# A change to a kernel

A Trainium2 kernel in raw Bass. Each change is traced through the code before it is run; then its result is given, and at the end why.

## The inputs

From the reference program:

~~~python
kernel_name = 'mk_conv_attn_hybrid_d4_conv_nhwc128_r4_1b296e'
~~~

The reference program's inputs, by name, type and shape:

~~~text
x: float32 [16, 56, 56, 32]
L0_conv_w_qkv: float32 [32, 384]
L0_conv_pos_emb: float32 [13, 13]
L0_conv_w_out: float32 [128, 32]
L0_conv_b_out: float32 [32]
L1_conv_router: float32 [64, 10, 32]
L1_conv_bo_time: float32 [32]
L1_conv_bo_send: float32 [32]
L1_conv_bo_recv: float32 [32]
L1_conv_g1: float32 [32]
L1_conv_be1: float32 [32]
L1_conv_g2: float32 [32]
L1_conv_be2: float32 [32]
L1_conv_g3: float32 [32]
L1_conv_be3: float32 [32]
L1_conv_g4: float32 [32]
L1_conv_be4: float32 [32]
L1_conv_W1a: float32 [32, 128]
L1_conv_b1a: float32 [128]
L1_conv_W2a: float32 [128, 32]
L1_conv_b2a: float32 [32]
L1_conv_W1b: float32 [32, 128]
L1_conv_b1b: float32 [128]
L1_conv_W2b: float32 [128, 32]
L1_conv_b2b: float32 [32]
L2_attn_W_Q: float32 [32, 32]
L2_attn_W_K: float32 [32, 32]
L2_attn_W_V: float32 [32, 32]
L2_ffn_gate_w: float32 [16, 32]
L2_ffn_gate_b: float32 [16]
L2_ffn_weight1: float32 [16, 33, 128]
L2_ffn_weight2: float32 [16, 129, 32]
L3_attn_Wq: float32 [32, 32]
L3_attn_Wk: float32 [32, 32]
L3_attn_Wv: float32 [32, 32]
L3_ffn_gate_w: float32 [16, 32]
L3_ffn_gate_b: float32 [16]
L3_ffn_weight1: float32 [16, 33, 128]
L3_ffn_weight2: float32 [16, 129, 32]
~~~

## The kernel

This version passes the check below. Parts that the changes do not touch are left out, as marked.

~~~python
from contextlib import ExitStack
import concourse.bass as bass
from concourse import mybir
from concourse.alu_op_type import AluOpType as ALU
class Shared:
    pass
F32, BF16, I32 = mybir.dt.float32, mybir.dt.bfloat16, mybir.dt.int32
ACT = mybir.ActivationFunctionType
AX = mybir.AxisListType
P = 128
C = 32
S = 56 * 56
NT = -(-S // P)
LAST = S - (NT - 1) * P
NEG = -1e30
def make_constants(nc, ctx):
    def sb(name, shape, dt):
        return ctx.enter_context(nc.sbuf_tensor(name, shape, dt))
    k = Shared()
    k.ident = sb("ident", [P, P], F32)
# ... lines 21 to 25 left out
    with nc.Block() as block:
        @block.gpsimd
        def _(pool):
# ... lines 29 to 45 left out
            nc.gpsimd.tensor_copy(k.ident_bf[:], k.ident[:]).then_inc(made, 1)
# ... lines 47 to 50 left out
def token_stats(nc, m, eps, tag):
# ... lines 52 to 54 left out
    with ExitStack() as ctx:
        def sem(name):
            return ctx.enter_context(nc.semaphore(f"{tag}_{name}"))
# ... lines 58 to 66 left out
        with nc.Block() as block:
            @block.vector
            def _(dve):
                def sum_squares(g):
                    dve.wait_ge(squared, g + 1)
                    nc.vector.tensor_reduce(var[:, g * W:(g + 1) * W], sq[:, g % 2], AX.X,
                                            ALU.add).then_inc(var_summed, 1)
                for g in range(NG):
                    nc.vector.tensor_reduce(mean[g], tok[g], AX.X, ALU.add).then_inc(summed, 1)
                    dve.wait_ge(summed, g + 1)
                    nc.vector.tensor_scalar(mean[g], mean[g], 1.0 / C, None, ALU.mult).then_inc(scaled, 1)
# ... lines 78 to 86 left out
                nc.vector.tensor_scalar(var[:], var[:], 1.0 / C, eps, ALU.mult, ALU.add).then_inc(var_scaled, 1)
                dve.wait_ge(rooted, 1)
                nc.vector.reciprocal(m.rstd[:, 0:m.NB, :].rearrange("p b t -> p (b t)"), sd[:]).then_inc(pad_done, 1)
                nc.vector.memset(m.mean[:, m.NB, :], 0.0).then_inc(pad_done, 1)
                nc.vector.memset(m.rstd[:, m.NB, :], 1.0).then_inc(pad_done, 1)
                dve.wait_ge(pad_done, 3)
            @block.scalar
            def _(act):
                for g in range(NG):
                    act.wait_ge(centred, g + 1)
                    if g >= 2:
                        act.wait_ge(var_summed, g - 1)
                    nc.scalar.activation(sq[:, g % 2], cent[:, g % 2], ACT.Square).then_inc(squared, 1)
                act.wait_ge(var_scaled, 1)
                nc.scalar.activation(sd[:], var[:], ACT.Sqrt).then_inc(rooted, 1)
def causal_attention(nc, m, k, wq, wk, wv, tag):
    NB = m.NB
    QB = 512
    NJ = -(-S // QB)
    QT = QB // P
    TAIL = NJ - 1
    LT = NT - 1
    def rows(t):
        return P if t < LT else LAST
    def width(j):
        return QB if j < TAIL else LAST
    def q_tiles(j):
        return QT if j < TAIL else 1
# ... lines 115 to 122 left out
        return [("b01", j, 0), ("b23", j, 0)] + [("c", j, n) for n in range(0, QT * j, 2)]
    SU = [x for j in range(NJ) for x in score_units(j)]
    MU = [x for j in range(NJ) for x in max_units(j)]
    NS, NM = len(SU), len(MU)
    s_begin = [next(i for i, x in enumerate(SU) if x[1] == j) for j in range(NJ)]
# ... lines 128 to 135 stand in the diff
    RING, RE = 3, 11
    assert (NS + NM) % RING == 0 and (S_AHEAD + M_AHEAD) % RING == 0 and NS % RE == 0
    TURN_S = [(x, 0) for x in SU[S_AHEAD:]] + [(x, 1) for x in SU[:S_AHEAD]]
    TURN_M = [(x, 0) for x in MU[M_AHEAD:]] + [(x, 1) for x in MU[:M_AHEAD]]
    BATCH = []
# ... lines 141 to 145 left out
    at_step = [[] for _ in range(NS)]
    for b in BATCH:
        i = max(b[2] - 3, 0)
        at_step[i].append(("pv",) + b)
        if b[2] == s_end[b[0]]:
# ... lines 151 to 158 stand in the diff
    TURN = []
    done_s = 0
    for p in range(NS + NM):
        if (p + 1) * NS // (NS + NM) > done_s:
            TURN.append(("S", done_s, p % RING))
            TURN += at_step[done_s]
# ... lines 165 to 171 stand in the diff
        PRO += [("vT", f, 1), ("q", f, 1)]
        fresh = [("M", n) for n in range(m_begin[f], m_end[f]) if n < M_AHEAD] if f < 4 else []
        if f == 6:
            fresh = [("M", n) for n in range(m_begin[4], M_AHEAD)]
        if f == 2:
            fresh = [("S", n) for n in range(s_begin[0], s_end[0])] + fresh
        if f == 3:
            fresh = [("S", n) for n in range(s_begin[1], s_end[1])] + fresh
# ... lines 180 to 191 stand in the diff
        for x in entries:
            at[x] = dict(seen)
            kind = MOVES[x[0]]
            seen[kind] += x[3] - x[2] if x[0] == "pv" else 1
# ... lines 196 to 210 stand in the diff
            return [(n, 0, QB, 0, 0), (n + 1, 0, QB, 1, 0)]
        if kind == "d1":
            return [(QT * j, 0, QB, 0, 0), (QT * j + 1, P, QB, 1, 0)]
        if kind == "d2":
            return [(QT * j + 2, 2 * P, QB, 0, 0), (QT * j + 3, 3 * P, QB, 0, 2 * P)]
# ... lines 216 to 219 left out
    with ExitStack() as ctx:
        def sb(name, shape, dt=F32):
            return ctx.enter_context(nc.sbuf_tensor(f"{tag}_{name}", shape, dt))
        def pb(name, shape, dt=F32):
            return ctx.enter_context(nc.psum_tensor(f"{tag}_{name}", shape, dt))
        def sem(name):
            return ctx.enter_context(nc.semaphore(f"{tag}_{name}"))
        V = sb("v", [P, 2, NT, C])
        RES = sb("res", [P, NT, C])
        VT = sb("vT", [P, 2, S])
        QT_ = sb("qT", [P, 2, S])
        E = sb("e", [P, RE, 2 * QB])
# ... lines 232 to 238 stand in the diff
        A = sb("A", [C, QT, C])
        WF = sb("wf", [P, C + 1])
        WQ, WK, WV = sb("wq", [C, C]), sb("wk", [C, C]), sb("wv", [C, C])
        WQB, WKB = sb("wqb", [C, C]), sb("wkb", [C, C])
        R = [pb(f"r{i}", [P, 2 * QB]) for i in range(RING)]
        ACC = pb("acc", [P, QB])
        MI = pb("mi", [P, QB])
        w_in, w_mm, w_out = sem("w_in"), sem("w_mm"), sem("w_out")
        with nc.Block() as block:
            @block.sync
            def _(sp):
                sp.dma_start(WQ[:], wq).then_inc(w_in, 16)
                sp.dma_start(WK[:], wk).then_inc(w_in, 16)
                sp.dma_start(WV[:], wv).then_inc(w_in, 16)
            @block.tensor
            def _(pe):
                pe.wait_ge(w_in, 48)
                b = k.basis[:, 0:C]
                nc.tensor.matmul(MI[0:C, 0:C], WQ[:], b, start=True, stop=True).then_inc(w_mm, 1)
                pe.wait_ge(w_out, 1)
                nc.tensor.matmul(MI[0:C, 0:C], WK[:], b, start=True, stop=True).then_inc(w_mm, 1)
                pe.wait_ge(w_out, 2)
                nc.tensor.matmul(MI[0:C, 0:C], WQB[:], WKB[:], start=True, stop=True).then_inc(w_mm, 1)
                pe.wait_ge(w_out, 3)
                nc.tensor.matmul(MI[:, 0:C], k.basis[:], WV[:], start=True, stop=True).then_inc(w_mm, 1)
            @block.vector
            def _(dve):
                dve.wait_ge(w_mm, 1)
                nc.vector.tensor_copy(WQB[:], MI[0:C, 0:C]).then_inc(w_out, 1)
                dve.wait_ge(w_mm, 2)
                nc.vector.tensor_copy(WKB[:], MI[0:C, 0:C]).then_inc(w_out, 1)
                dve.wait_ge(w_mm, 3)
                nc.vector.tensor_scalar(A[:], MI[0:C, None, 0:C].to_broadcast([C, QT, C]), float(C) ** -0.5, None,
                                        ALU.mult).then_inc(w_out, 1)
                dve.wait_ge(w_mm, 4)
                nc.vector.tensor_copy(WF[:, 0:C], MI[:, 0:C]).then_inc(w_out, 1)
# ... lines 275 to 289 stand in the diff
                    pool.sem_inc(s, OFF)
                def prepare(g, img, par):
                    if g is not None:
                        pool.wait_ge(pv_done, value("pv", g, 0))
                    nc.gpsimd.tensor_tensor(
                        RES[:, :, 1:C], m.T[:, img, :, 1:C],
                        m.mean[:, img, :][:, :, None].to_broadcast([P, NT, C - 1]), ALU.subtract).then_inc(pool_step, 1)
                    pool.wait_ge(pool_step, img + 1)
                    nc.gpsimd.tensor_tensor(
                        V[:, par, :, 1:C], RES[:, :, 1:C],
                        m.rstd[:, img, :][:, :, None].to_broadcast([P, NT, C - 1]), ALU.mult).then_inc(v_ready, 1)
# ... lines 301 to 313 stand in the diff
                                                pattern=[[1, LAST]], channel_multiplier=-1).then_inc(mask_done, 1)
                    else:
                        w = QB if kind == "d1" else 2 * P
                        e = E[:, slot, 0:2 * w].rearrange("p (a b) -> p a b", a=2)[:, :, 0:P]
                        nc.gpsimd.affine_select(out=e, in_=e, compare_op=ALU.is_ge, fill=0.0, base=0,
                                                pattern=[[0, 2], [1, P]], channel_multiplier=-1).then_inc(mask_done, 1)
                prepare(None, 0, 0)
# ... lines 321 to 340 stand in the diff
                def ring_free(g, entries, at, x):
                    prev = before_in_ring(entries, x)
                    if prev is not None:
                        if prev[0] == "S":
                            pe.wait_ge(exp_done, value("s", g, at[prev]["s"] + 1))
# ... lines 346 to 359 stand in the diff
                        r = rows(u)
                        g0 = C * b
                        last = nc.tensor.matmul(R[slot][0:r, b * QB + o:b * QB + o + c1 - c0],
                                                VT[g0:g0 + C, par, u * P:u * P + r],
                                                QT_[g0:g0 + C, par, j * QB + c0:j * QB + c1], start=True, stop=True)
                    last.then_inc(s_full, 1)
                def maxima(unit, par, slot):
                    kind, j, n = unit
                    bank = R[slot]
                    def dots(b, o, t, r, c0, c1, start, stop):
                        g0 = 2 * C + C * b
# ... lines 371 to 387 left out
                    elif kind == "c":
                        for b in range(2):
                            i, c = (n + b) // j, (n + b) % j
                            last = dots(b, 0, QT * j + i, P, c * QB, c * QB + QB, True, True)
                    elif kind == "tc":
# ... lines 393 to 399 stand in the diff
                    last.then_inc(m_full, 1)
                def mi_free(g, entries, at, x):
                    earlier = [y for y in entries[:entries.index(x)] if MOVES[y[0]] in ("a", "v")]
                    if earlier and MOVES[earlier[-1][0]] == "a":
                        pe.wait_ge(mi_read, value("a", g, at[x]["a"]))
                    elif earlier:
                        pe.wait_ge(ot_ready, value("v", g, at[x]["v"]))
                    elif g is not None:
                        pe.wait_ge(mi_read, value("a", g, 0))
                        pe.wait_ge(ot_ready, value("v", g, 0))
                def item(g, img, par, entries, at, x):
                    kind, j, _ = x
                    mi_free(g, entries, at, x)
                    w = width(j)
# ... lines 414 to 420 stand in the diff
                            last = nc.tensor.matmul(MI[:, i * P:i * P + r],
                                                    VR[0:r, t].rearrange("p a c -> p (a c)"),
                                                    k.ident[0:r, 0:r], start=True, stop=True)
                    elif kind == "q":
# ... lines 425 to 448 stand in the diff
                            last = nc.tensor.matmul(MI[0:r, o:o + C + 1], O[0:n, (par + j) % 2, i * P:i * P + r],
                                                    WF[0:n, :], start=True, stop=True)
                    last.then_inc(mi_full, 1)
                def weigh(g, par, x):
                    _, j, v0, v1 = x
                    pe.wait_ge(exp_done, value("s", g, v1 - S_AHEAD))
                    masks = sum(SU[v] in DIAG for v in range(v1))
                    if any(SU[v] in DIAG for v in range(v0, v1)):
                        pe.wait_ge(mask_done, value("mask", g, masks - N0["mask"]))
                    if v0 == s_begin[j]:
                        pe.wait_ge(acc_read, value("acc", g, j))
                    order = [u for v in range(s_begin[j], s_end[j]) for u, *_ in tiles_of_unit(SU[v])]
                    for v in range(v0, v1):
                        for u, c0, c1, b, o in tiles_of_unit(SU[v]):
# ... lines 463 to 482 stand in the diff
                                pe.wait_ge(mi_read, value("a", None, AT0[("q", first, 1)]["a"] + 1))
# ... lines 484 to 514 stand in the diff
                    act.sem_inc(s, OFF)
                def item(g, par, at, x):
                    kind, j, _ = x
                    w = width(j)
                    act.wait_ge(mi_full, value("item", g, at[x]["a"] + at[x]["v"] + 1))
                    dst = VT if kind == "vT" else QT_
                    nc.scalar.copy(dst[:, par, j * QB:j * QB + w], MI[:, 0:w]).then_inc(mi_read, 1)
                def weights(g, at, x, unit, slot):
                    kind = unit[0]
                    act.wait_ge(s_full, value("s", g, at[x]["s"] + 1))
                    bank = R[x[2]]
                    n = {"pair": 2 * QB, "d1": 2 * QB - P, "d2": 3 * P, "t1": 2 * QB, "t2": QB}[kind]
                    last = nc.scalar.activation(E[:, slot, 0:n], bank[:, 0:n], ACT.Exp)
                    if kind == "t2":
                        last = nc.scalar.activation(E[0:LAST, slot, QB:QB + LAST], bank[0:LAST, QB:QB + LAST], ACT.Exp)
                    last.then_inc(exp_done, 1)
                nc.scalar.preload_act_table(ACT.Exp)
                for x in PRO:
                    if x[0] == "S":
# ... lines 534 to 568 stand in the diff
                                                ALU.max)
                        last = nc.vector.tensor_reduce(mx[:, 1:QT, 1],
                                                       bank[:, QB:QB + 3 * P].rearrange("p (a b) -> p a b", a=3),
                                                       AX.X, ALU.max)
# ... lines 573 to 580 left out
                    elif kind == "tc":
                        last = nc.vector.tensor_reduce(MT[0:LAST, n:n + 2],
                                                       bank[0:LAST].rearrange("p (a b) -> p a b", a=2), AX.X, ALU.max)
                    else:
                        last = nc.vector.tensor_reduce(MT[0:LAST, TAIL:TAIL + 1], bank[0:LAST, 0:LAST], AX.X, ALU.max)
# ... lines 586 to 626 stand in the diff
    step(nc.vector.tensor_single_scalar(y.bitcast(I32), v.bitcast(I32), 1, ALU.logical_shift_right))
    step(nc.vector.tensor_scalar(y.bitcast(I32), y.bitcast(I32), -1.0, float(MAGIC), ALU.mult, ALU.add))
    for _ in range(3):
        step(nc.vector.tensor_tensor(t, y, y, ALU.mult))
# ... lines 631 to 634 left out
def token_mlps(nc, m, k, w, eps, tag):
    QD = 4
    NQ = m.NB // QD
    PAIR = 2 if NQ % 2 == 0 else 1
    QB, TB = 512, 4
    NF = -(-NT // TB)
    W = NT * QD
    def rows(t):
        return P if t < NT - 1 else LAST
    def span(f):
        return QB * f, min(QB * (f + 1), S)
    with ExitStack() as ctx:
        def sb(name, shape, dt=F32):
            return ctx.enter_context(nc.sbuf_tensor(f"{tag}_{name}", shape, dt))
        def pb(name, shape, dt=F32):
            return ctx.enter_context(nc.psum_tensor(f"{tag}_{name}", shape, dt))
        def sem(name):
            return ctx.enter_context(nc.semaphore(f"{tag}_{name}"))
        X = [sb(f"x{s}", [P, NT, QD, C]) for s in range(PAIR)]
# ... lines 654 to 676 left out
        with nc.Block() as block:
            @block.sync
            def _(sp):
# ... lines 680 to 691 left out
                for name, t in ROW.items():
                    sp.dma_start(t[:], w[name][None, :].to_broadcast([P, C])).then_inc(w_in, 16)
# ... lines 694 to 696 left out
            def _(pe):
                pe.wait_ge(w_in, 16 * LOADS)
                for i in range(2):
                    nc.tensor.matmul(U[i][:, 0:1], W1[i][0:C, :], BC[i][:], start=True, stop=True).then_inc(w_mm, 1)
# ... lines 701 to 736 left out
        N = NF * QD
        VS = NL * (4 + RSQRT_STEPS)
        with nc.Fori(0, NQ // PAIR) as o:
            with nc.Block() as block:
                @block.gpsimd
                def _(pool):
# ... lines 743 to 747 left out
                    for s in range(PAIR):
                        img = bass.ds((o * PAIR + s) * QD, QD)
# ... lines 750 to 753 left out
                    for n, (s, which) in enumerate(LNS):
                        pool.wait_ge(centred, o * NL + n + 1)
                        nc.gpsimd.tensor_tensor(SQ[s][:], X[s][:], X[s][:], ALU.mult).then_inc(squared, 1)
                        if which in (2, 4):
# ... lines 758 to 760 left out
                            img = bass.ds((o * PAIR + s) * QD, QD)
# ... lines 762 to 809 left out
                def _(pe):
                    for q, (s, i) in enumerate(MLPS):
                        t0 = q * NF
                        n0 = q * N
# ... lines 814 to 865 left out
                def _(act):
                    nc.scalar.preload_act_table(ACT.Gelu)
                    for q, (s, i) in enumerate(MLPS):
                        t0, n0 = q * NF, q * N
# ... lines 870 to 907 left out
SLOT = 64
HEADS = 4
def window_attention(nc, m, k, wqkvT, pos, w_out, b_out, eps, tag, load=None):
    NB = m.NB
# ... lines 912 to 915 left out
    NF = -(-NT // 4)
# ... lines 917 to 919 left out
    def rows(t):
        return P if t < NT - 1 else LAST
    with ExitStack() as ctx:
        def sb(name, shape, dt=F32):
            return ctx.enter_context(nc.sbuf_tensor(f"{tag}_{name}", shape, dt))
        def pb(name, shape, dt=F32):
            return ctx.enter_context(nc.psum_tensor(f"{tag}_{name}", shape, dt))
        def sem(name):
            return ctx.enter_context(nc.semaphore(f"{tag}_{name}"))
# ... lines 929 to 933 left out
        OT = sb("ot", [P, S])
# ... lines 935 to 958 left out
            def _(sp):
                for i, t in enumerate((WQT, WKT, WVT)):
                    sp.dma_start(t[:], wqkvT[i * P:(i + 1) * P, :].rearrange("(h d) c -> d h c", d=C)).then_inc(w_in, 16)
                sp.dma_start(WO[:], w_out.rearrange("(h d) c -> d h c", d=C)).then_inc(w_in, 16)
                sp.dma_start(BO[:], b_out[:, None]).then_inc(w_in, 16)
                for q in range(K):
                    a, b = WS - 1 - q // WS, WS - 1 - q % WS
                    sp.dma_start(MSK[BIAS + q:BIAS + q + 1, 0, :].rearrange("p (a b) -> p a b", a=WS),
                                 pos[None, a:a + WS, b:b + WS]).then_inc(w_in, 16)
                if load:
                    load(sp)
# ... lines 970 to 1051 left out
        shift_in = sem("shift_in")
        s_full, exp_done, pv_done = sem("s_full"), sem("exp_done"), sem("pv_done")
# ... lines 1054 to 1074 left out
        with nc.Block() as block:
            @block.tensor
            def _(pe):
# ... lines 1078 to 1105 left out
                def maxima(n, par, i):
                    pe.wait_ge(mk_ready, n + 2)
                    pe.wait_ge(mk_half, n + 2)
                    pe.wait_ge(max_done, n + 1)
                    for last in pairs(MXB, par, i, MK, k_slot(i)):
                        pass
                    last.then_inc(mx_full, 1)
# ... lines 1113 to 1116 left out
                def weigh(g, par, i, at):
# ... lines 1118 to 1408 left out
E_ = 16
TOPK = 8
TAKEN = -3.0e38
def expert_choice(nc, m, k, gate_wT, gate_b, weight1, weight2, tag):
    QD = 4
    NH = 2
    NI = QD * NH
    NO = m.NB // NI
    QB = 512
# ... lines 1418 to 1420 left out
    def rows(t):
        return P if t < NT - 1 else LAST
    def span(f):
        return QB * f, min(QB * (f + 1), S)
    with ExitStack() as ctx:
        def sb(name, shape, dt=F32):
            return ctx.enter_context(nc.sbuf_tensor(f"{tag}_{name}", shape, dt))
        def pb(name, shape, dt=F32):
            return ctx.enter_context(nc.psum_tensor(f"{tag}_{name}", shape, dt))
        def sem(name):
            return ctx.enter_context(nc.semaphore(f"{tag}_{name}"))
# ... lines 1432 to 1441 left out
        SAME = sb("same", [P, QD, C])
        M8 = sb("m8", [P, TOPK])
        NM = sb("nm", [P, 1])
# ... lines 1445 to 1451 left out
        OT = sb("oT", [C, NI, E_])
        OB = sb("ob", [P, C])
        OK = sb("ok", [P, QD, C])
        RING = 4
        R = [pb(f"r{i}", [P, QB]) for i in range(RING)]
        PP = pb("pp", [P, QD * C])
        SM = [pb(f"sm{i}", [P, P]) for i in range(3)]
# ... lines 1459 to 1461 left out
            def _(dve):
                nc.vector.memset(GW[:], 0.0).then_inc(w_set, 1)
                nc.vector.memset(PT[:], 1.0).then_inc(w_set, 1)
                dve.wait_ge(w_set, 2)
            @block.gpsimd
            def _(pool):
                s1, s2 = sem("s1"), sem("s2")
                nc.gpsimd.memset(SAME[:], 1.0).then_inc(s1, 1)
                pool.wait_ge(s1, 1)
                n = 1
                for h in range(NH):
                    part = SAME[h * 64:(h + 1) * 64]
                    for sign, base in ((1, 0), (-1, E_ - 1)):
                        nc.gpsimd.affine_select(out=part, in_=part, compare_op=ALU.is_ge, fill=0.0, base=base,
                                                pattern=[[-sign * E_, QD], [0, C]],
                                                channel_multiplier=sign).then_inc(s1, 1)
                        n += 1
                        pool.wait_ge(s1, n)
            @block.sync
            def _(sp):
                sp.wait_ge(w_set, 1)
                for b in range(QD):
                    sp.dma_start(GW[b * C:(b + 1) * C, b * E_:(b + 1) * E_], gate_wT).then_inc(w_in, 16)
                for b in range(NI):
                    sp.dma_start(GB[b * E_:(b + 1) * E_, :], gate_b[:, None]).then_inc(w_in, 16)
                sp.dma_start(W1[:], weight1.rearrange("e d h -> d e h")).then_inc(w_in, 16)
                sp.dma_start(W2[:], weight2[:, 0:HID, :].rearrange("e h o -> h e o")).then_inc(w_in, 16)
                sp.dma_start(B2[:], weight2[:, HID, :].rearrange("e o -> o e"), allow_slow_non_contiguous=True).then_inc(w_in, 16)
                sp.wait_ge(w_in, 16 * (QD + NI + 3))
        norm_step = sem("norm_step")
        ring_full, ring_read_a, ring_read_v = sem("ring_full"), sem("ring_read_a"), sem("ring_read_v")
        vec, exp_done = sem("vec"), sem("exp_done")
# ... lines 1494 to 1501 left out
        with nc.Fori(0, NO) as o:
            with nc.Block() as block:
# ... lines 1504 to 1599 left out
                def _(dve):
                    for h in range(NH):
                        img = bass.ds(o * NI + h * QD, QD)
# ... lines 1603 to 1653 left out
NB = 16
# ... lines 1655 to 1658 left out
        def _(pool):
            nc.gpsimd.memset(m.T[:, m.NB], 0.0).then_inc(cleared, 1)
            pool.wait_ge(cleared, 1)
            nc.gpsimd.memset(m.T[LAST:P, :, NT - 1], 0.0).then_inc(cleared, 1)
            pool.wait_ge(cleared, 2)
# ... lines 1664 to 1672 left out
        def _(sp):
            for i in range(m.NB):
                sp.dma_start(out[i, 0:(NT - 1) * P, :].rearrange("(t p) c -> p t c", p=P),
                             m.T[:, i, 0:NT - 1, :]).then_inc(stored, 16)
                sp.dma_start(out[i, (NT - 1) * P:S, :], m.T[0:LAST, i, NT - 1, :]).then_inc(stored, 16)
            sp.wait_ge(stored, 32 * m.NB)
def program(nc, a, out):
    with ExitStack() as ctx:
        k = make_constants(nc, ctx)
        m = Shared()
        m.NB = NB
        m.sem = lambda name: ctx.enter_context(nc.semaphore(name))
        m.T = ctx.enter_context(nc.sbuf_tensor("T", [P, NB + 1, NT, C], F32))
# ... lines 1686 to 1708 left out
    for name, value in inputs.items():
# ... lines 1710 to 1723 left out
~~~

## The check

Each version is built for the chip and then run in the instruction-level simulator with its race detector on. The run must end, and the outputs must be finite and agree with the reference within bounds. A version can fail by a data race, a semaphore race, a deadlock, NaN or inf, wrong values, a read of memory that it has not written, or a refusal by the build. The simulator fills memory that was never written with NaN and refuses most reads of bytes that still belong to an earlier tile.

## Change 1, to the kernel above

~~~diff
--- before.py
+++ after.py
@@ -128,8 +128,6 @@
     m_begin = [next(i for i, x in enumerate(MU) if x[1] == j) for j in range(NJ)]
     s_end = s_begin[1:] + [NS]
     m_end = m_begin[1:] + [NM]
-    SLOT = [0, 1, 2, 3, 0, 1, 3]
-    HELD = {("now", 6): 3, ("next", 0): 4, ("next", 1): 5, ("next", 3): 6}
     DIAG = [x for x in SU if x[0] in ("d1", "d2", "t2")]
     ND = len(DIAG)
     S_AHEAD, M_AHEAD = s_end[1], 27
@@ -151,8 +149,6 @@
             at_step[min(i + 1, NS - 1)].append(("acc", b[0], 0))
     for j, i in ((0, 3), (1, 6), (2, 12), (3, 22), (4, 30), (5, 42), (6, 43)):
         at_step[i].append(("final", j, 0))
-    for j, nxt, i in ((3, 0, 2), (4, 0, 10), (5, 0, 20), (6, 0, 32), (0, 1, 34), (1, 1, 36), (2, 1, 40)):
-        at_step[i].append(("shift", j, nxt))
     for f, i in enumerate((11, 14, 18, 23, 28, 34, 39)):
         at_step[i].append(("vT", f, 1))
         at_step[i + 2].append(("q", f, 1))
@@ -165,7 +161,13 @@
             done_s += 1
         else:
             TURN.append(("M", p - done_s, p % RING))
-    ring_of_turn = [x for x in TURN if x[0] in "SM"]
+    def of_next(x):
+        if x[0] == "S":
+            return TURN_S[x[1]][1]
+        if x[0] == "M":
+            return TURN_M[x[1]][1]
+        return x[0] in ("vT", "q")
+    END = [x for x in TURN if not of_next(x)]
     PRO = []
     n_ring = 0
     for f in range(NJ):
@@ -180,12 +182,8 @@
         for kind, n in fresh:
             PRO.append((kind, n, n_ring % RING))
             n_ring += 1
-        if f in (1, 2):
-            PRO.append(("shift", f - 1, 1))
-    PRO.append(("shift", 2, 1))
-    ring_of_pro = [x for x in PRO if x[0] in "SM"]
-    assert len(ring_of_pro) == S_AHEAD + M_AHEAD
-    MOVES = {"S": "s", "M": "m", "vT": "a", "q": "a", "shift": "a", "final": "v", "acc": "acc", "pv": "pv"}
+    assert n_ring == S_AHEAD + M_AHEAD
+    MOVES = {"S": "s", "M": "m", "vT": "a", "q": "a", "final": "v", "acc": "acc", "pv": "pv"}
     def counted(entries):
         seen = dict.fromkeys(set(MOVES.values()), 0)
         at = {}
@@ -196,15 +194,20 @@
         return at, seen
     AT0, N0 = counted(PRO)
     AT1, N1 = counted(TURN)
+    AT2, _ = counted(END)
+    def turn(g):
+        return (TURN, AT1) if g < NB - 1 else (END, AT2)
     N0["mask"], N1["mask"] = 4, ND
-    N0["block"], N1["block"] = 4, NJ
+    N0["shift"], N1["shift"] = 0, NJ
     N0["item"], N1["item"] = N0["a"] + N0["v"], N1["a"] + N1["v"]
     OFF = 32
     def value(kind, g, n):
         return OFF + n if g is None else g * N1[kind] + (OFF + N0[kind] + n)
+    def shifts(img, j):
+        return 32 * (img * NT + min(QT * (j + 1), NT))
     def before_in_ring(entries, x):
-        i = entries.index(x)
-        return entries[i - RING] if i >= RING else None
+        same = [y for y in entries[:entries.index(x)] if y[0] in "SM" and y[2] == x[2]]
+        return same[-1] if same else None
     def tiles_of_unit(x):
         kind, j, n = x
         if kind == "pair":
@@ -232,7 +235,7 @@
         MX = sb("mx", [P, 2, QT, 10])
         MT = sb("mt", [P, 8])
         VR = sb("vr", [P, NT, QT, C])
-        ZB = sb("zb", [P, 4, QT, QT, C])
+        NM = sb("nm", [P, 2, NJ, QT])
         O = sb("o", [P, 2, QB])
         RD = sb("rd", [P, QT])
         OT = sb("ot", [P, 2, QT, C])
@@ -275,15 +278,25 @@
                 for g in range(4):
                     nc.vector.tensor_copy(WF[g * C:(g + 1) * C, C:C + 1], k.ident[0:C, 0:1]).then_inc(w_out, 1)
                 nc.vector.memset(V[:, :, :, 0:1], 1.0).then_inc(w_out, 1)
-                nc.vector.memset(ZB[:], 0.0).then_inc(w_out, 1)
                 nc.vector.memset(MX[:], -3.0e38).then_inc(w_out, 1)
-                dve.wait_ge(w_out, 11)
+                dve.wait_ge(w_out, 10)
         v_ready, vr_ready, pool_step = sem("v_ready"), sem("vr_ready"), sem("pool_step")
         s_full, exp_done, mask_done, pv_done = sem("s_full"), sem("exp_done"), sem("mask_done"), sem("pv_done")
-        m_full, max_read, shift_ready = sem("m_full"), sem("max_read"), sem("shift_ready")
+        m_full, max_read, block_max, shift_in = sem("m_full"), sem("max_read"), sem("block_max"), sem("shift_in")
         mi_full, mi_read, ot_ready = sem("mi_full"), sem("mi_read"), sem("ot_ready")
         acc_read, rd_ready, t_added = sem("acc_read"), sem("rd_ready"), sem("t_added")
         with nc.Block() as block:
+            @block.sync
+            def _(sp):
+                for img in range(NB):
+                    for j in range(NJ):
+                        nq, r = q_tiles(j), rows(QT * j)
+                        sp.wait_ge(block_max, img * NJ + j + 1)
+                        for i in range(nq):
+                            c = j * QB + i * P
+                            for g0 in (0, C):
+                                sp.dma_start(QT_[g0:g0 + 1, img % 2, c:c + r], NM[0:r, img % 2, j, i:i + 1],
+                                             allow_slow_non_contiguous=True).then_inc(shift_in, 16)
             @block.gpsimd
             def _(pool):
                 for s in (v_ready, vr_ready, mask_done, t_added):
@@ -301,13 +314,11 @@
                     pool.wait_ge(v_ready, img + (OFF + 1))
                     if g is not None:
                         pool.wait_ge(mi_full, value("item", g, 0))
-                    pool.nop(nofuse=True)
                     nc.gpsimd.tensor_scalar(VR[:], V[:, par][:, :, None, :].to_broadcast([P, NT, QT, C]), 1.0, 0.0,
                                             ALU.mult, ALU.add).then_inc(vr_ready, 1)
                 def mask(g, at, x, unit, slot):
                     kind = unit[0]
                     pool.wait_ge(exp_done, value("s", g, at[x]["s"] + 1))
-                    pool.nop(nofuse=True)
                     if kind == "t2":
                         e = E[0:LAST, slot, QB:QB + LAST]
                         nc.gpsimd.affine_select(out=e, in_=e, compare_op=ALU.is_ge, fill=0.0, base=0,
@@ -321,20 +332,20 @@
                 for x in PRO:
                     if x[0] == "S" and SU[x[1]] in DIAG:
                         mask(None, AT0, x, SU[x[1]], x[1] % RE)
-                with pool.Fori(0, NB // 2) as pair_of:
-                    for par in range(2):
-                        g = pair_of * 2 + par
+                for g in range(NB):
+                    par = g % 2
+                    entries, at = turn(g)
+                    if g < NB - 1:
                         prepare(g, g + 1, 1 - par)
-                        for x in TURN:
-                            if x[0] == "S" and TURN_S[x[1]][0] in DIAG:
-                                mask(g, AT1, x, TURN_S[x[1]][0], (x[1] + S_AHEAD) % RE)
-                            elif x[0] == "final":
-                                j = x[1]
-                                nq, r = q_tiles(j), rows(QT * j)
-                                pool.wait_ge(ot_ready, value("v", g, j + 1))
-                                pool.nop(nofuse=True)
-                                t = m.T[0:r, g, QT * j:QT * j + nq, :]
-                                nc.gpsimd.tensor_tensor(t, t, OT[0:r, (par + j) % 2, 0:nq], ALU.add).then_inc(t_added, 1)
+                    for x in entries:
+                        if x[0] == "S" and TURN_S[x[1]][0] in DIAG:
+                            mask(g, at, x, TURN_S[x[1]][0], (x[1] + S_AHEAD) % RE)
+                        elif x[0] == "final":
+                            j = x[1]
+                            nq, r = q_tiles(j), rows(QT * j)
+                            pool.wait_ge(ot_ready, value("v", g, j + 1))
+                            t = m.T[0:r, g, QT * j:QT * j + nq, :]
+                            nc.gpsimd.tensor_tensor(t, t, OT[0:r, (par + j) % 2, 0:nq], ALU.add).then_inc(t_added, 1)
                 pool.wait_ge(t_added, OFF + NB * NJ)
             @block.tensor
             def _(pe):
@@ -346,14 +357,12 @@
                         else:
                             pe.wait_ge(max_read, value("m", g, at[prev]["m"] + 1))
                     elif g is not None:
-                        i = entries.index(x)
-                        old = entries[i - RING]
-                        of_pro = i - RING + 1
+                        before, at0, n0 = (PRO, AT0, N0) if g == 0 else (TURN, AT1, N1)
+                        old = [y for y in before if y[0] in "SM" and y[2] == x[2]][-1]
                         if old[0] == "S":
-                            pe.wait_ge(exp_done, value("s", g, AT1[old]["s"] + 1 - N1["s"]))
-                            pe.wait_ge(max_read, value("m", g, of_pro))
+                            pe.wait_ge(exp_done, value("s", g, at0[old]["s"] + 1 - n0["s"]))
                         else:
-                            pe.wait_ge(max_read, value("m", g, max(of_pro, AT1[old]["m"] + 1 - N1["m"])))
+                            pe.wait_ge(max_read, value("m", g, at0[old]["m"] + 1 - n0["m"]))
                 def scores(unit, par, slot):
                     kind, j, _ = unit
                     for u, c0, c1, b, o in tiles_of_unit(unit):
@@ -393,7 +402,6 @@
                         for b in range(2):
                             last = dots(b, 0, LT, LAST, (n + b) * QB, (n + b) * QB + QB, True, True)
                     else:
-                        pe.nop(nofuse=True)
                         nc.tensor.matmul(bank[0:LAST, 0:LAST], k.ident_bf[0:LAST, 0:LAST], k.mask_qk[0:LAST, 0:LAST],
                                          start=True, stop=False)
                         last = dots(0, 0, LT, LAST, LT * P, S, False, True)
@@ -414,7 +422,6 @@
                     if kind == "vT":
                         if j == 0:
                             pe.wait_ge(vr_ready, img + (OFF + 1))
-                        pe.nop(nofuse=True)
                         for i in range(q_tiles(j)):
                             t = QT * j + i
                             r = rows(t)
@@ -425,24 +432,11 @@
                         earlier = [y for y in entries[:entries.index(x)] if MOVES[y[0]] in ("a", "v")]
                         if MOVES[earlier[-1][0]] == "v":
                             pe.wait_ge(mi_read, value("a", g, at[("vT", j, 1)]["a"] + 1))
-                        pe.nop(nofuse=True)
                         last = nc.tensor.matmul(MI[:, 0:w], A[:].rearrange("p r c -> p (r c)"),
                                                 VT[0:C, par, j * QB:j * QB + w], start=True, stop=True)
-                    elif kind == "shift":
-                        pe.wait_ge(shift_ready, img * NJ + (OFF + j + 1))
-                        pe.nop(nofuse=True)
-                        nc.tensor.matmul(MI[:, 0:w], A[:].rearrange("p r c -> p (r c)"),
-                                         VT[0:C, par, j * QB:j * QB + w], start=True, stop=False)
-                        for i in range(q_tiles(j)):
-                            t = QT * j + i
-                            r = rows(t)
-                            last = nc.tensor.matmul(MI[:, i * P:i * P + r],
-                                                    ZB[0:r, SLOT[j], i].rearrange("p a c -> p (a c)"),
-                                                    k.ident[0:r, 0:r], start=False, stop=i == q_tiles(j) - 1)
                     else:
                         n = P if j else C
                         pe.wait_ge(acc_read, value("acc", g, j + 1))
-                        pe.nop(nofuse=True)
                         for i in range(q_tiles(j)):
                             r = rows(QT * j + i)
                             o = i * (C + 1)
@@ -463,20 +457,18 @@
                             r = rows(u)
                             cg = C * (u % 4) if j else 0
                             same = [y for y in order if y % 4 == u % 4] if j else order
-                            if r < P:
-                                pe.nop(nofuse=True)
                             last = nc.tensor.matmul(ACC[cg:cg + C, c0:c1], V[0:r, par, u, :],
                                                     E[0:r, v % RE, b * QB + o:b * QB + o + c1 - c0],
                                                     start=u == same[0], stop=u == same[-1])
                         last.then_inc(pv_done, 1)
                 for x in PRO:
                     if x[0] in ("S", "M"):
-                        ring_free(None, ring_of_pro, AT0, x)
+                        ring_free(None, PRO, AT0, x)
                         unit = (SU if x[0] == "S" else MU)[x[1]]
                         first = unit[1] if x[1] == (s_begin if x[0] == "S" else m_begin)[unit[1]] else None
                         if x[0] == "S":
                             if first is not None:
-                                pe.wait_ge(mi_read, value("a", None, AT0[("shift", first, 1)]["a"] + 1))
+                                pe.wait_ge(shift_in, shifts(0, first))
                             scores(unit, 0, x[2])
                         else:
                             if first is not None:
@@ -484,31 +476,29 @@
                             maxima(unit, 0, x[2])
                     else:
                         item(None, 0, 0, PRO, AT0, x)
-                with pe.Fori(0, NB // 2) as pair_of:
-                    for par in range(2):
-                        g = pair_of * 2 + par
-                        for x in TURN:
-                            if x[0] == "S":
-                                unit, nxt = TURN_S[x[1]]
-                                ring_free(g, ring_of_turn, AT1, x)
-                                if x[1] == 0:
-                                    pe.wait_ge(mi_read, value("a", g, 0))
-                                elif SU.index(unit) == s_begin[unit[1]]:
-                                    pe.wait_ge(mi_read, value("a", g, AT1[("shift", unit[1], nxt)]["a"] + 1))
-                                scores(unit, 1 - par if nxt else par, x[2])
-                            elif x[0] == "M":
-                                unit, nxt = TURN_M[x[1]]
-                                ring_free(g, ring_of_turn, AT1, x)
-                                if x[1] == 0:
-                                    pe.wait_ge(mi_read, value("a", g, 0))
-                                elif nxt and MU.index(unit) == m_begin[unit[1]]:
-                                    pe.wait_ge(mi_read, value("a", g, AT1[("q", unit[1], 1)]["a"] + 1))
-                                maxima(unit, 1 - par if nxt else par, x[2])
-                            elif x[0] == "pv":
-                                weigh(g, par, x)
-                            elif x[0] != "acc":
-                                nxt = x[2]
-                                item(g, g + nxt, 1 - par if nxt else par, TURN, AT1, x)
+                for g in range(NB):
+                    par = g % 2
+                    entries, at = turn(g)
+                    for x in entries:
+                        if x[0] == "S":
+                            unit, nxt = TURN_S[x[1]]
+                            ring_free(g, entries, at, x)
+                            if SU.index(unit) == s_begin[unit[1]]:
+                                pe.wait_ge(shift_in, shifts(g + nxt, unit[1]))
+                            scores(unit, 1 - par if nxt else par, x[2])
+                        elif x[0] == "M":
+                            unit, nxt = TURN_M[x[1]]
+                            ring_free(g, entries, at, x)
+                            if x[1] == 0:
+                                pe.wait_ge(mi_read, value("a", g, 0))
+                            elif nxt and MU.index(unit) == m_begin[unit[1]]:
+                                pe.wait_ge(mi_read, value("a", g, at[("q", unit[1], 1)]["a"] + 1))
+                            maxima(unit, 1 - par if nxt else par, x[2])
+                        elif x[0] == "pv":
+                            weigh(g, par, x)
+                        elif x[0] != "acc":
+                            nxt = x[2]
+                            item(g, g + nxt, 1 - par if nxt else par, entries, at, x)
             @block.scalar
             def _(act):
                 for s in (exp_done, mi_read, acc_read):
@@ -534,35 +524,37 @@
                         weights(None, AT0, x, SU[x[1]], x[1] % RE)
                     elif x[0] != "M":
                         item(None, 0, AT0, x)
-                with act.Fori(0, NB // 2) as pair_of:
-                    for par in range(2):
-                        g = pair_of * 2 + par
-                        for x in TURN:
-                            if x[0] == "S":
-                                unit, nxt = TURN_S[x[1]]
-                                act.wait_ge(pv_done, value("pv", g, x[1] + S_AHEAD - RE + 1))
-                                weights(g, AT1, x, unit, (x[1] + S_AHEAD) % RE)
-                            elif x[0] == "acc":
-                                j = x[1]
-                                w, n = width(j), P if j else C
-                                act.wait_ge(pv_done, value("pv", g, s_end[j]))
-                                old = ("final", (j - 2) % NJ, 0)
-                                seen = AT1[old]["a"] + AT1[old]["v"] + 1
-                                act.wait_ge(mi_full, value("item", g, seen if j >= 2 else seen - N1["item"]))
-                                nc.scalar.copy(O[0:n, (par + j) % 2, 0:w], ACC[0:n, 0:w]).then_inc(acc_read, 1)
-                            elif x[0] in ("vT", "q", "shift"):
-                                item(g, 1 - par if x[2] else par, AT1, x)
+                for g in range(NB):
+                    par = g % 2
+                    entries, at = turn(g)
+                    for x in entries:
+                        if x[0] == "S":
+                            unit, nxt = TURN_S[x[1]]
+                            act.wait_ge(pv_done, value("pv", g, x[1] + S_AHEAD - RE + 1))
+                            weights(g, at, x, unit, (x[1] + S_AHEAD) % RE)
+                        elif x[0] == "acc":
+                            j = x[1]
+                            w, n = width(j), P if j else C
+                            act.wait_ge(pv_done, value("pv", g, s_end[j]))
+                            old = ("final", (j - 2) % NJ, 0)
+                            if j >= 2:
+                                act.wait_ge(mi_full, value("item", g, at[old]["a"] + at[old]["v"] + 1))
+                            elif g > 0:
+                                act.wait_ge(mi_full, value("item", g - 1, AT1[old]["a"] + AT1[old]["v"] + 1))
+                            nc.scalar.copy(O[0:n, (par + j) % 2, 0:w], ACC[0:n, 0:w]).then_inc(acc_read, 1)
+                        elif x[0] in ("vT", "q"):
+                            item(g, 1 - par if x[2] else par, at, x)
             @block.vector
             def _(dve):
-                for s in (max_read, shift_ready, ot_ready, rd_ready, pv_done, mi_full, s_full, m_full):
+                for s in (max_read, ot_ready, rd_ready, pv_done, mi_full, s_full, m_full):
                     dve.sem_inc(s, OFF)
-                def maxima(g, img, nxt, par, at, x, unit):
+                def maxima(g, img, par, at, x, unit):
                     kind, j, n = unit
                     bank = R[x[2]]
                     mx = MX[:, (par + j) % 2]
                     seen = at[x]["m"] + 1
                     if MU.index(unit) == m_begin[j]:
-                        dve.wait_ge(shift_ready, img * NJ + (OFF + j))
+                        dve.wait_ge(block_max, img * NJ + j)
                     dve.wait_ge(m_full, value("m", g, seen))
                     if kind == "b01":
                         nc.vector.tensor_reduce(mx[:, :, 0], bank[:, 0:QB].rearrange("p (a b) -> p a b", a=QT), AX.X,
@@ -586,41 +578,35 @@
                     last.then_inc(max_read, 1)
                     if MU.index(unit) == m_end[j] - 1:
                         dve.wait_ge(max_read, value("m", g, seen))
-                        if g is not None:
-                            held = HELD.get(("next" if nxt else "now", j))
-                            y = AT1[("shift", held, 0)] if held is not None else {"a": -1, "v": 0}
-                            dve.wait_ge(mi_full, value("item", g, y["a"] + y["v"] + 1))
+                        if img >= 2:
+                            dve.wait_ge(shift_in, shifts(img - 2, j))
                         if j < TAIL:
-                            n = QT + j
-                            nc.vector.tensor_reduce(ZB[:, SLOT[j], :, :, 0],
-                                                    mx[:, :, None, 0:n].to_broadcast([P, QT, QT, n]), AX.X, ALU.max,
-                                                    negate=True).then_inc(shift_ready, 1)
+                            nc.vector.tensor_reduce(NM[:, par, j], mx[:, :, 0:QT + j], AX.X, ALU.max,
+                                                    negate=True).then_inc(block_max, 1)
                         else:
-                            n = TAIL + 1
-                            nc.vector.tensor_reduce(ZB[0:LAST, SLOT[j], 0, :, 0],
-                                                    MT[0:LAST, None, 0:n].to_broadcast([LAST, QT, n]), AX.X, ALU.max,
-                                                    negate=True).then_inc(shift_ready, 1)
+                            nc.vector.tensor_reduce(NM[0:LAST, par, j, 0:1], MT[0:LAST, 0:TAIL + 1], AX.X, ALU.max,
+                                                    negate=True).then_inc(block_max, 1)
                 for x in PRO:
                     if x[0] == "M":
-                        maxima(None, 0, 0, 0, AT0, x, MU[x[1]])
-                with dve.Fori(0, NB // 2) as pair_of:
-                    for par in range(2):
-                        g = pair_of * 2 + par
-                        for x in TURN:
-                            if x[0] == "M":
-                                unit, nxt = TURN_M[x[1]]
-                                maxima(g, g + nxt, nxt, 1 - par if nxt else par, AT1, x, unit)
-                            elif x[0] == "final":
-                                j = x[1]
-                                nq, r = q_tiles(j), rows(QT * j)
-                                md = MI[0:r, 0:nq * (C + 1)].rearrange("p (q c) -> p q c", c=C + 1)
-                                dve.wait_ge(mi_full, value("item", g, AT1[x]["a"] + AT1[x]["v"] + 1))
-                                nc.vector.reciprocal(RD[0:r, 0:nq, None], md[:, :, C:C + 1]).then_inc(rd_ready, 1)
-                                dve.wait_ge(t_added, value("v", g, j - 1))
-                                dve.wait_ge(rd_ready, value("v", g, j + 1))
-                                nc.vector.tensor_tensor(OT[0:r, (par + j) % 2, 0:nq], md[:, :, 0:C],
-                                                        RD[0:r, 0:nq, None].to_broadcast([r, nq, C]),
-                                                        ALU.mult).then_inc(ot_ready, 1)
+                        maxima(None, 0, 0, AT0, x, MU[x[1]])
+                for g in range(NB):
+                    par = g % 2
+                    entries, at = turn(g)
+                    for x in entries:
+                        if x[0] == "M":
+                            unit, nxt = TURN_M[x[1]]
+                            maxima(g, g + nxt, 1 - par if nxt else par, at, x, unit)
+                        elif x[0] == "final":
+                            j = x[1]
+                            nq, r = q_tiles(j), rows(QT * j)
+                            md = MI[0:r, 0:nq * (C + 1)].rearrange("p (q c) -> p q c", c=C + 1)
+                            dve.wait_ge(mi_full, value("item", g, at[x]["a"] + at[x]["v"] + 1))
+                            nc.vector.reciprocal(RD[0:r, 0:nq, None], md[:, :, C:C + 1]).then_inc(rd_ready, 1)
+                            dve.wait_ge(t_added, value("v", g, j - 1))
+                            dve.wait_ge(rd_ready, value("v", g, j + 1))
+                            nc.vector.tensor_tensor(OT[0:r, (par + j) % 2, 0:nq], md[:, :, 0:C],
+                                                    RD[0:r, 0:nq, None].to_broadcast([r, nq, C]),
+                                                    ALU.mult).then_inc(ot_ready, 1)
 HID = 128
 MAGIC = 0x5F3759DF
 def rsqrt_steps(nc, y, v, t, step):
~~~

### Trace

1. Hunks in the diff's order.
 - `SLOT`, `HELD`, the "shift" steps of `at_step` and those of `PRO` go.
 - `of_next`, `END` and `AT2` appear; `turn(g)` picks `TURN` or `END`.
 - `N0["block"]` becomes `N0["shift"]`; `shifts(img, j)` is new; `before_in_ring` now goes by slot.
 - `ZB` becomes `NM` [P, 2, NJ, QT].
 - The setup loses one memset, and its last wait drops from 11 to 10.
 - `shift_ready` becomes `block_max` and `shift_in`.
 - A new sync body issues DMAs from `NM` into rows 0 and C of `QT_`.
 - The GpSimd, TensorE, ScalarE and VectorE `Fori` loops become Python loops over 16 images. The nops go.
 - `ring_free`, the `acc` wait and the score waits change. VectorE's `maxima` writes `NM`.

2. Do rows 0 and C suffice? `scores` uses `g0 = C * b`, and its units carry b in 0..1, so it reads groups at 0 and 32. `maxima` uses `g0 = 2 * C + C * b`, groups 64 and 96. The DMA touches only rows that scores alone read, and the maxima groups stay unshifted.

3. Is overwriting row 0 the same as adding to it? The removed code added `ZB` to A^T V; the new code replaces the row. `V[:, :, :, 0:1]` is 1.0, so the row acts as a shift, provided that column 0 of `A` is zero. That depends on `k.basis`, whose lines are left out. The constant channel is meant only for the shift and the denominator, which fits a zero column. Nothing printed contradicts it.

4. Shapes. S = 3136, NT = 25, LAST = 64, NJ = 7. For j = 0 there are four tiles of 128. The destination `QT_[g0:g0+1, img % 2, c:c + r]` is [1, 128]; the source `NM[0:r, img % 2, j, i:i + 1]` is [128, 1]. Both hold 128 fp32 elements. The tail has c = 3072, r = 64 and ends at 3136. A DMA may cross partitions this way. Whether the builder accepts [1, r] against [r, 1] is not shown. The reduce gives [128, 4] from [128, 4, 4+j], with 4+j at most 9 inside a width of 10; the tail gives [64, 1] from [64, 7]. Both are legal.

5. Setup count: two copies, the scaled `A`, the `WF` copy, four column copies and two memsets give 10. `wait_ge(w_out, 10)` agrees.

6. Ring waits. For g = 0, `before` is `PRO`: `value("s", 0, at0[old]["s"] + 1 - n0["s"])` is 32 + at0 + 1, the exact exp of that entry. For g = 5, with `TURN`, it is 4*N1 + 32 + N0 + at + 1, again exact. In `END` the slots survive from `TURN`, and `before_in_ring` now looks for the same slot, so gaps do no harm. The last image's predecessor is g = 14, which ran `TURN`.

7. `END` counts. Current-image S and M entries come first in `TURN_S` and `TURN_M`, so their indices and counts match. With vT and q gone, `AT2` counts only finals, and all four engines take that same `at`. The `acc` wait for j < 2 uses `g - 1` with `AT1`; at g = 0 there is no earlier final in the loop. Skipping `prepare` at g = 15 removes only an image that nobody reads.

8. Can the loop hang? TensorE's first score of block j waits for `shift_in`, which needs `block_max`, which needs the M units of block j. In `PRO`, M of blocks 0 and 1 come at f = 0 and 1; S of block 0 comes at f = 2 and S of block 1 at f = 3. In `TURN` the removed shift entries sat between the M units and the scores, and the relative order of the rest is unchanged. Sync takes blocks in image order, as VectorE produces them. No cycle appears.

9. Is the DMA write of `QT_` ordered after the q copy? `maxima` on TensorE waits for `mi_read` of that q before its first unit; VectorE waits for `m_full`; sync waits for `block_max`. The chain closes. Old scores of the image two earlier finished before ScalarE's exp, which precedes the q copy on ScalarE.

10. Does `shift_in` identify the DMAs it is meant to? Each tile issues two DMAs, `.then_inc(shift_in, 16)`, so block 0 adds 8 × 16 = 128 and `shifts(0, 0)` = 128. Between blocks sync waits only with `sp.wait_ge(block_max, img * NJ + j + 1)`; it never waits on `shift_in`.
 - VectorE's first reduce makes `block_max` 1, and the eight DMAs of block 0 go out. Its second makes it 2, and eight more go out on the same semaphore.
 - Does anything hold block 1's reduce until block 0's DMAs land? VectorE waits for `block_max` and `m_full`; its `shift_in` wait is under `if img >= 2`. TensorE issues M of block 1 at f = 1, before its first `shift_in` wait at f = 2. Nothing holds it.
 - So block 1's DMAs may be in flight while TensorE waits for 128.

11. Could queue order save this? The Trainium skill's DMA page says completion is not FIFO per issuing engine, and that two DMAs in flight sharing one semaphore can let a wait for the earlier pass on the later one's increments. Here both sides have 128 elements in the slowest non-unit dimension, so each DMA splits over 16 engines, each adding 1. Fifteen engines through nine DMAs would give 135 while the last is still on its sixth. The wait for 128 passes, and scores of block 0 can read row 0 or 32 before the shift lands.

12. A middle trip: image 5, block 2 waits for 32 * (125 + 12) = 4384. Block 3's DMAs add to the same count as soon as its reduce ends, again with no `shift_in` wait between. VectorE's guard for `NM`, `shifts(img - 2, j)`, is far behind but is met by the same mixed increments. The last wait, `shifts(15, 6)` = 12800, is the total and is sound.

13. Removed nops: each stood between a wait and an instruction of the same queue, and the waits remain. No ordering goes with them.

14. Weighing. Rings, counts, the `END` turn and the buffer chains close. The open fault is the shared `shift_in`: intermediate totals are awaited while later blocks' DMAs may already add to it. The stale read of `QT_` follows from it and is met after it. The forecast is a semaphore race at the first scores; the doubt is whether the detector treats DMAs of one queue as completing in order.

Verdict before the run: it fails with a semaphore race (chance of passing: 36 in 100).

### Result

The version failed with a semaphore race.

~~~text
SemaphoreRace: PE (I-8353) waits for semaphore $170 L2a_shift_in >= 128, which can be met by SP (I-6629) (incremented it to 16), SP (I-6630) (incremented it to 32), SP (I-6631) (incremented it to 48), SP (I-6632) (incremented it to 64), SP (I-6633) (incremented it to 80), SP (I-6634) (incremented it to 96), SP (I-6635) (incremented it to 112), SP (I-6636) (incremented it to 128) and also by SP (I-6631) (incremented it to 48), SP (I-6632) (incremented it to 64), SP (I-6633) (incremented it to 80), SP (I-6634) (incremented it to 96), SP (I-6635) (incremented it to 112), SP (I-6636) (incremented it to 128), SP (I-6638) (incremented it to 144), SP (I-6639) (incremented it to 160): on hardware the wait may pass after either.
~~~

## Trying a fix

Step 10 found it: PE's I-8353 awaits block 0's 128, the eight DMAs I-6629 to I-6636. I-6638 and I-6639 belong to block 1 and can replace I-6629 and I-6630. Each block must land before the next is issued; one sync wait covers every reader.

~~~diff
--- before.py
+++ after.py
@@ -298,4 +298,5 @@
                                 sp.dma_start(QT_[g0:g0 + 1, img % 2, c:c + r], NM[0:r, img % 2, j, i:i + 1],
                                              allow_slow_non_contiguous=True).then_inc(shift_in, 16)
+                        sp.wait_ge(shift_in, shifts(img, j))
             @block.gpsimd
             def _(pool):
~~~

Every uncounted increment now follows a wait for the complete earlier total, so both TensorE's and VectorE's waits on `shift_in` have one meaning. The totals match: 8 DMAs for a full block, 2 for the tail, 400 × 2 × 16 = 12800 in all. The new wait depends only on DMAs already issued, so it adds no cycle. The risk is a fault hidden behind the first, such as a nonzero column 0 of `A` or an unguarded buffer. Chance of passing: 82 in 100.

The patched version passed the check.

The run confirms that sync's added wait closes the race and hides no second fault that this check finds; the patched version was not run on a chip. The patch cures the fault and keeps the DMA path of the change. The try's "must land before the next is issued" is stricter than the rule: on one semaphore the next block's DMAs may also be ordered after the waits for the earlier total, and on separate semaphores two blocks may be in flight together. It gives up the overlap between one block's shift DMAs and the next block's. The same wait also makes VectorE's `shifts(img - 2, j)` guard of `NM` exact, so no other place needs mending.

## Why change 1 failed

The deciding rule is on the Trainium skill's DMA page: DMAs issued by one engine do not complete in FIFO order, and with two in flight on one semaphore a wait for the earlier can pass on the later one's increments.

Before the change no DMA carried the shift: VectorE's `shift_ready` and ScalarE's `mi_read` each counted single instructions.

A chip would be harmed: `scores` could read a row of `QT_` whose shift has not landed (not run).

The trace in hindsight. The forecast was right, and for the real cause. Steps 10 and 11 decided it, and steps 8 and 12 recount well (4384, 12800).

Step 13 is false in "each stood between a wait and an instruction": the nop under `if r < P:` stood in `weigh`'s tile loop, directly before a matmul. Its "the waits remain" is false for the nop of the removed "shift" item, whose `pe.wait_ge(shift_ready, ...)` went with it.

Step 3 rested on left-out `k.basis` lines; the patched version's agreement with the reference bears its conclusion out. Step 7's "`AT2` counts only finals" holds for the items alone: `counted` still counts the S, M, acc and pv entries of `END`.

The first result settles step 14's doubt, since the detector does not take one queue's DMAs as completing in order. It also settles step 4's, since the [1, r] from [r, 1] DMA was built.

To carry over. When a change lets a queue issue successive groups of DMAs that increment one semaphore, and a consumer waits for a running total, check that something orders the next group's increments after that total has been reached, or after the consumer's wait for it.
